# A change to a kernel

A Trainium2 kernel in raw Bass. Each change is traced through the code before it is run; then its result is given, and at the end why.

## The inputs

The reference program's inputs, by name, type and shape:

~~~text
x: float32 [2, 256, 128]
ctx_1024: float32 [2, 512, 128]
mask_BxS2_bf1: bool [2, 512]
mask_BxS2_bk0: bool [2, 512]
L0_attn_Wq: float32 [128, 128]
L0_attn_Aq: float32 [128, 8]
L0_attn_Bq: float32 [8, 128]
L0_attn_Wk: float32 [128, 128]
L0_attn_Ak: float32 [128, 8]
L0_attn_Bk: float32 [8, 128]
L0_attn_Wv: float32 [128, 128]
L0_attn_Av: float32 [128, 8]
L0_attn_Bv: float32 [8, 128]
L0_attn_Wp: float32 [128, 128]
L0_xattn_ln1_s: float32 [128]
L0_xattn_ln1_b: float32 [128]
L0_xattn_lnc_s: float32 [128]
L0_xattn_lnc_b: float32 [128]
L0_xattn_Wq: float32 [128, 1024]
L0_xattn_Wkv: float32 [128, 2048]
L0_xattn_null_kv: float32 [2, 64]
L0_xattn_Wo: float32 [1024, 128]
L0_xattn_lno_s: float32 [128]
L0_xattn_lno_b: float32 [128]
L0_ffn_gate_w: float32 [8, 128]
L0_ffn_balance_bias: float32 [8]
L0_ffn_w1: float32 [8, 256, 128]
L0_ffn_w2: float32 [8, 128, 256]
L1_attn_Wq: float32 [128, 128]
L1_attn_bq: float32 [128]
L1_attn_Wk: float32 [128, 128]
L1_attn_bk: float32 [128]
L1_attn_Wv: float32 [128, 128]
L1_attn_bv: float32 [128]
L1_attn_Wo: float32 [128, 128]
L1_attn_bo: float32 [128]
L1_xattn_Wq: float32 [128, 128]
L1_xattn_bq: float32 [128]
L1_xattn_Wk: float32 [128, 128]
L1_xattn_bk: float32 [128]
L1_xattn_Wv: float32 [128, 128]
L1_xattn_bv: float32 [128]
L1_xattn_Wo: float32 [128, 128]
L1_xattn_bo: float32 [128]
L1_ffn_gate_w: float32 [64, 128]
L1_ffn_gate_b: float32 [64]
L1_ffn_w1: float32 [64, 88, 128]
L1_ffn_w2: float32 [64, 128, 88]
L1_ffn_w3: float32 [64, 88, 128]
L1_ffn_ws1: float32 [176, 128]
L1_ffn_ws2: float32 [128, 176]
L1_ffn_ws3: float32 [176, 128]
~~~

## The kernel

This version passes the check below. Parts that the changes do not touch are left out, as marked.

~~~python
from contextlib import ExitStack
import numpy as np
import concourse.bass as bass
from concourse import mybir
P = 128
B, T, S2 = 2, 256, 512
N = B * T
NT = N // P
H = 16
DH = P // H
XC = 8
XD = 64
E0, F0, K0 = 8, 256, 2
E1, F1, K1, CAP = 64, 88, 6, 64
# ... lines 15 to 22 left out
F32, F16, BF16, U8 = mybir.dt.float32, mybir.dt.float16, mybir.dt.bfloat16, mybir.dt.uint8
ALU = mybir.AluOpType
ACT = mybir.ActivationFunctionType
AX = mybir.AxisListType.X
ds = bass.ds
# ... lines 28 to 34 stand in the diff
    p = np.arange(P)
    c = np.zeros((P, C_ALL), np.float32)
    c[:, C_ID:C_ID + P] = np.eye(P)
    c[:, C_KM:C_KM + 4] = p[:, None] % 32 // DH == np.arange(4)
    slope = np.float32(2.0 ** -0.5 * (2.0 ** -0.5) ** np.arange(H))
    heads = [8 * (i // 4) + i % 4 + 4 * k for i in range(PAIRS_A) for k in range(2)]
    c[:, C_SL:C_SL + 2 * H] = np.repeat(slope[heads], 2)
    c[:, C_QS] = -np.float32(DH ** -0.5) / slope[p // DH]
    j = np.arange(P)
    near = np.where(j[None] <= p[:, None], j[None] - p[:, None], 1e34)
    c[:, C_REL:C_REL + BLK] = np.concatenate([near, j[None] - p[:, None] - P, near], 1)
    c[:, C_SUM:C_SUM + P] = p[:, None] == p[None] // 64 * 64 + 32 + np.where(p[None] % 64 < 32, p[None] % 32 // DH, 0)
# ... lines 47 to 53 stand in the diff
    g[:, G_ID:G_ID + P] = np.eye(P)
    g[:, G_SLOT:G_SLOT + E1 * CAP] = np.arange(E1 * CAP)[None] // E1 + 1
    return c, g
def decoder(nc, x, ctx, mask_x0, mask_x1, consts, halfs, cols, rows, gate_rows, lora, w_a0, w_x0, wq_t_x0, wo_x0, null_kv,
            gate0, w_e0, w_a1, w_x1, w_out, gate1, w13_e1, w2_e1, ws13, ws2, out):
    with ExitStack() as stack:
        def sb(name, shape, dt=F32):
            return stack.enter_context(nc.sbuf_tensor(name, shape, dt))
        def sem(name):
            return stack.enter_context(nc.semaphore(name))
        ps = stack.enter_context(nc.psum_tensor("ps", [P, 8, 512], F32))
        PT_BANK, O_BANK, Y_BANK = 4, 6, 7
        cs = sb("cs", [P, C_ALL])
        hs = sb("hs", [P, G_ALL], F16)
        vec = sb("vec", [P, len(COLS)])
        row = sb("row", [P, len(ROWS), P])
        grow = sb("grow", [P, E0 + E1])
        ident = cs[:, C_ID:C_ID + P]
        ident16 = hs[:, G_ID:G_ID + P]
# ... lines 73 to 77 left out
        WRING = 4
# ... lines 79 to 82 left out
        g1w = sb("g1w", [P, E1])
# ... lines 84 to 86 left out
        RING = 4
        w13r = sb("w13r", [P, RING, 4, F1])
        w2r = sb("w2r", [F1, RING, 2, P])
        mask_words = sb("mask_words", [P, 2, B, S2 // 4], mybir.dt.uint32)
        maskb = mask_words[:].bitcast(U8)
        X = sb("X", [P, NT, P])
        XB = sb("XB", [P, NT, P])
        R = sb("R", [P, NT, P])
# ... lines 95 to 101 stand in the diff
        QT = sb("QT", [P, N])
        OT = sb("OT", [P, N])
        VM = sb("VM", [P, 4, 8, 4, VW])
        region = sb("region", [P, 8192])
        def part_of(buffer, first, **sizes):
            names = " ".join(sizes)
            width = int(np.prod(list(sizes.values())))
            return buffer[:, first:first + width].rearrange(f"p ({names}) -> p {names}", **sizes)
# ... lines 110 to 125 left out
        zh = sb("zh", [P, P], F16)
        region2 = sb("region2", [P, 5120])
        KM = part_of(region2, 3072, r=4, c=N)
        KX = part_of(region2, 0, r=4, c=N)
# ... lines 130 to 133 left out
        TR = tuple(part_of(region, 4104 + 1024 * i, t=4, q=T) if i < HR - 1 else part_of(region2, 4096, t=4, q=T)
                   for i in range(HR))
        KC = part_of(region2, 0, i=2, s=S2)
        QC = part_of(region2, 1024, i=2, q=T)
        VC = part_of(region2, 1536, i=3, t=4, d=P)
        OC = sb("OC", [P, XC, T])
        OC_late = (part_of(CN[:].rearrange("p t d -> p (t d)"), 0, c=4, q=T), part_of(region2, 3072, c=4, q=T))
# ... lines 141 to 150 left out
        PNT = sb("PNT", [H, N])
# ... lines 152 to 175 left out
        EX = part_of(CNf, 0, t=NT, e=E1)
        SC = part_of(CNf, 256, t=NT, e=E1)
        SB = part_of(CNf, 512, t=NT, e=E1 + 2)
        T8 = sb("T8", [P, NT, 8])
        MARK = 1e38
        RP = sb("RP", [P, NT, E1 + 2])
        SEL = part_of(npf, 256, t=NT, e=E1)
        SELh = sb("SELh", [P, NT, E1], F16)
        WT = part_of(npf, 512, t=NT, e=E1)
        XH = sb("XH", [P, NT, P], F16)
        XL = sb("XL", [P, NT, P], F16)
        QS = sb("QS", [P, NT, E1], F16)
        PH = region[:].bitcast(F16).rearrange("p (t s e) -> p t s e", t=NT, s=CAP)
        XBT = part_of(region2, 0, e=E1, s=CAP)
        e0f = e0w[:].rearrange("p e k f -> p (e k f)")
        ZG = part_of(e0f[0:F1, :], 0, k=2, n=N)
        ZH = part_of(e0f[0:F1, :], 1024, k=2, n=N)
# ... lines 193 to 199 stand in the diff
            small = sem("load_small")
            late = sem("load_late")
            x = sem("load_x")
            consts = sem("load_consts")
            halfs = sem("load_halfs")
            lora = sem("load_lora")
            w_a0 = sem("load_w_a0")
            ctx = sem("load_ctx")
# ... lines 208 to 246 left out
        ring_full = tuple(sem(f"weights_in_{r}") for r in range(4))
        X0_FULL = 16 * 2 * XC // WRING
# ... lines 249 to 302 left out
        A0_STEPS = tuple(range(16)) + 3 * (None,)
        L1_STEPS = tuple(range(16, 32)) + 2 * (None,) + tuple(range(32, 48)) + 3 * (None,)
        def run_pairs(eng, pair, ahead=0):
            for t in range(RING):
                pair(t, t)
            with eng.Fori(1, PAIRS // RING - ahead) as i:
                for r in range(RING):
                    pair(RING * i + r, r)
            for t in range(PAIRS - RING * ahead, PAIRS + 2):
                pair(t, t % RING)
        def known(t):
            return isinstance(t, int)
# ... lines 315 to 325 left out
        class e1:
# ... lines 327 to 332 left out
            queue = sem("e1_queue")
            parts = sem("e1_parts")
            onehot = sem("e1_onehot")
            gather_ps = sem("e1_gather_ps")
            gather_act = sem("e1_gather_act")
# ... lines 338 to 345 stand in the diff
            hg = sem("e1_hg")
            y = sem("e1_y")
            ys = sem("e1_ys")
            added = sem("e1_added")
        PAIRS = E1 // 2
        block = stack.enter_context(nc.Block())
        @block.sync
        def _(sp):
            sp.dma_start(lora_sb[:], lora).then_inc(ld.lora, 16)
            sp.dma_start(X[:], x.rearrange("(t p) d -> p t d", p=P)).then_inc(ld.x, 16)
            sp.dma_start(cs[:, 0:C_NH], consts[:, 0:C_NH]).then_inc(ld.consts, 16)
            sp.dma_start(wa0[:], w_a0).then_inc(ld.w_a0, 16)
            sp.dma_start(hs[:, 0:G_SLOT], halfs[:, 0:G_SLOT]).then_inc(ld.halfs, 16)
            sp.dma_start(nkv[:], null_kv).then_inc(ld.small, 16)
            sp.dma_start(cs[:, C_NH:], consts[:, C_NH:]).then_inc(ld.small, 16)
            sp.dma_start(wqt, wq_t_x0).then_inc(ld.wo_all, 16)
            sp.dma_start(wo_all[:], wo_x0).then_inc(ld.wo_all, 16)
            sp.dma_start(vec[:], cols).then_inc(ld.small, 16)
            sp.dma_start(row[:], rows.broadcast_to([P, len(ROWS), P])).then_inc(ld.small, 16)
            sp.dma_start(grow[:], gate_rows.broadcast_to([P, E0 + E1])).then_inc(ld.small, 16)
            sp.dma_start(mask_words[:, 0], mask_x0.broadcast_to([P, B, S2 // 4])).then_inc(ld.small, 16)
            sp.dma_start(mask_words[:, 1], mask_x1.broadcast_to([P, B, S2 // 4])).then_inc(ld.small, 16)
            sp.dma_start(wout[:], w_out).then_inc(ld.late, 16)
            sp.dma_start(g0w[:], gate0).then_inc(ld.late, 16)
            sp.dma_start(wa1[:], w_a1).then_inc(ld.late, 16)
            sp.dma_start(wx1[:], w_x1).then_inc(ld.late, 16)
            sp.dma_start(g1w[:], gate1).then_inc(ld.late, 16)
            sp.dma_start(ws13_sb[:], ws13).then_inc(ld.late, 16)
            sp.dma_start(ws2_sb[:], ws2).then_inc(ld.late, 16)
            sp.dma_start(hs[:, G_SLOT:], halfs[:, G_SLOT:]).then_inc(ld.late, 16)
            for u in range(WRING):
                sp.dma_start(x0ring[:, u], w_x0[u]).then_inc(ring_full[u], 16)
            sp.dma_start(e0w[:], w_e0).then_inc(ld.late, 16)
            for u in range(WRING, UNITS):
# ... lines 380 to 396 stand in the diff
                sp.dma_start(tiles_out[:, 2 * half:2 * half + 2], X[:, 2 * half:2 * half + 2]).then_inc(stored, 16)
            sp.wait_ge(stored, 32)
        @block.gpsimd
        def _(pool):
            nc.gpsimd.memset(zh[:], 0.0).then_inc(const_ready, 1)
# ... lines 402 to 418 left out
            def based(b, n, which):
# ... lines 420 to 422 left out
                nc.gpsimd.tensor_tensor(XB[:, tiles], X[:, tiles],
                                        base[:, which, :].unsqueeze(1).broadcast_to([P, 2, P]),
# ... lines 425 to 436 left out
            for v in range(2 * UNITS):
# ... lines 438 to 445 left out
                if v < 2 * UNITS - 2:
                    for q in range(2):
                        last = nc.gpsimd.tensor_scalar(SR[:, v % HR, q, 0:S2], SR[:, v % HR, q, 0:S2], XI[:, v % HR, q:q + 1],
                                                       None, ALU.mult)
                    last.then_inc(x0.probs, 1)
                nc.gpsimd.tensor_tensor(PNN[:, 2 * b:2 * b + 2, h:h + 1], SR[:, v % HR, :, S2:SW],
                                        XI[:, v % HR, :].unsqueeze(2), ALU.mult).then_inc(x0.null_p, 1)
# ... lines 453 to 459 left out
                if v == 4:
                    pool.wait_ge(ln_done, normed(nm.A0_1))
                    pool.wait_ge(ld.small, SMALL)
                    nc.gpsimd.tensor_tensor(XB[:], X[:], row[:, 1, :].unsqueeze(1).broadcast_to([P, NT, P]),
# ... lines 464 to 485 left out
        def _(pe):
            def turn(k, n=None, bank=Y_BANK, tiles=range(NT), first=0):
                for i, t in enumerate(tiles):
                    if n is not None:
                        pe.wait_ge(ln_done, normed(n, i + 1))
                    last = nc.tensor.transpose(ps[:, bank, first + i * P:first + (i + 1) * P], k[:, t, :], ident)
                last.then_inc(turned, 1)
            def score(g):
                stage, (b, pair, r), bank = stage_of(g), place_of(g), 2 * (g % 2)
# ... lines 495 to 502 left out
                if stage == A1:
                    for c in range(T // W):
                        for k in range(2):
                            rows = slice(64 * pair + 32 * k, 64 * pair + 32 * k + 32)
                            if c:
                                shown = keys[rows, r, b * T + W * (c - 1):b * T + W * (c + 1)]
                            else:
                                shown = keys[rows, r, b * T:b * T + W].unsqueeze(1).broadcast_to([32, 2, W])
                            last = nc.tensor.matmul(
                                ps[W * (c % 2):W * (c % 2) + W, bank + k, (c // 2) * P:(c // 2 + 1) * P],
                                QT[rows, b * T + c * W:b * T + (c + 1) * W], shown, start=True, stop=True)
                            if c == T // W - 1:
                                last.then_inc(att.scores, 1)
                else:
                    for q in range(2):
                        for k in range(2):
                            rows = slice(64 * pair + 32 * k, 64 * pair + 32 * k + 32)
                            last = nc.tensor.matmul(ps[:, bank + k, q * P:q * P + (q + 1) * P],
                                                    QT[rows, b * T + q * P:b * T + (q + 1) * P],
                                                    keys[rows, r, b * T:b * T + (q + 1) * P], start=True, stop=True)
                            if q == 1:
                                last.then_inc(att.scores, 1)
            def flip(g):
                for k in range(2):
# ... lines 527 to 529 left out
                    for j in range(2 if stage_of(g) == A1 else 3):
                        last = nc.tensor.transpose(ps[:, PT_BANK + k, j * P:(j + 1) * P],
                                                   SRA[:, g % RING_A, k, j * P:(j + 1) * P], ident)
                    last.then_inc(att.flipped, 1)
            def attend(g):
                stage, j, (b, pair, r) = stage_of(g), seq_of(g), place_of(g)
# ... lines 536 to 545 left out
                for c in range(T // W if stage == A1 else 2):
                    for k in range(2):
# ... lines 548 to 552 left out
                        last = nc.tensor.matmul(
                            ps[64 * k:64 * k + VW, O_BANK, pair * T + span.start:pair * T + span.stop],
                            v[:, 2 * pair + k, :], PTA[:, g % RING_A, k, probs],
# ... lines 556 to 566 left out
            def sums(j):
                pe.wait_ge(att.heads_out, j + 1)
                for i in range(4):
                    last = nc.tensor.transpose(ps[:, Y_BANK, i * P:(i + 1) * P], OS[:, i // 2, i % 2 * P:(i % 2 + 1) * P],
                                               ident)
                last.then_inc(att.sums, 1)
            def spread(j):
                pe.wait_ge(att.inverse, 2 * j + 2)
                for i in range(4):
                    last = nc.tensor.transpose(ps[:, Y_BANK, i * P:(i + 1) * P],
                                               RX[:, i, :], ident)
# ... lines 578 to 628 left out
            def project_q(u, bank=J_BANK, first=0):
                b = u // XC
                pe.wait_ge(ring_full[u % WRING], 16 * (u // WRING + 1))
                nc.tensor.matmul(ps[:, bank, first:first + T], x0ring[:, u % WRING, 0, :], XT[:, b * T:(b + 1) * T],
                                 start=True, stop=True).then_inc(x0.q_ps, 1)
            def project_k(u, bank=J_BANK):
                b = u // XC
                pe.wait_ge(ring_full[u % WRING], 16 * (u // WRING + 1))
# ... lines 637 to 644 left out
            def x0_score(u):
                pe.wait_ge(x0.q, u + 1)
                pe.wait_ge(x0.k, u + 1)
                for q in range(2):
                    for k in range(2):
                        if u and q == 0:
                            pe.wait_ge(x0.neg, 2 * u - 1 + k)
                        rows = slice(XD * k, XD * k + XD)
                        nc.tensor.matmul(ps[:, S_BANK + 2 * k + q, :], QC[rows, u % 2, q * P:(q + 1) * P],
                                         KC[rows, u % 2, :], start=True, stop=True).then_inc(x0.scores, 1)
# ... lines 655 to 810 left out
            def shared_keys():
                for t in range(NT):
                    last = nc.tensor.transpose(ps[:, PT_BANK, t * P:(t + 1) * P], C[:, 4 * (t // 2) + t % 2, :], ident)
                last.then_inc(turned, 1)
                for b in range(B):
                    for t in range(4):
                        last = nc.tensor.matmul(ps[:, PT_BANK + 1, b:b + 1], C[:, 4 * b + t, :], mean_col[:],
                                                start=(t == 0), stop=(t == 3))
                last.then_inc(x1m.mean_ps, 1)
            def window_queries(b):
# ... lines 821 to 824 left out
                nc.tensor.matmul(ps[:, Y_BANK if b else PT_BANK, 0:T], wa1[:, 0, :], part,
# ... lines 826 to 851 left out
            nc.tensor.matmul(ps[:, PT_BANK + 1, B:2 * B], wx1[:, 2, :], MC[:], start=True, stop=True).then_inc(x1m.value_ps, 1)
# ... lines 853 to 858 left out
            for k in range(3):
                value = MVB[:, k - 1:k] if k else vec[:, 6:7]
                last = nc.tensor.matmul(ps[:, PT_BANK, k * P:(k + 1) * P], value.broadcast_to([P, P]),
# ... lines 862 to 953 left out
            for t in range(NT):
                last = nc.tensor.matmul(ps[:, 4, t * E1:(t + 1) * E1], XT[:, t * P:(t + 1) * P], g1w[:],
# ... lines 956 to 961 left out
            pe.wait_ge(e1.sel, SEL_DONE)
            for t in range(NT):
                for j in range(t + 1):
                    g = G_CUM if j == t else G_ONE
# ... lines 966 to 971 stand in the diff
                    nc.tensor.matmul(ps[:, O_BANK, t * P:(t + 1) * P], ZH[:, k, t * P:(t + 1) * P], ws2_sb[:, k, :],
                                     start=(t == 0 and k == 0), stop=False, skip_group_check=True)
            pe.wait_ge(e1.parts, 2)
            for g in range(8):
                for t in range(NT):
                    if t == 0:
                        pe.wait_ge(e1.onehot, g + 1)
                    if t == 0 and g >= 4:
                        pe.wait_ge(e1.gather_act, g - 3)
                    for part in (XH, XL):
                        last = nc.tensor.matmul(ps[:, g % 4, :], part[:, t, :],
                                                PH[:, t, 8 * g:8 * g + 8, :].rearrange("p s e -> p (s e)"),
                                                start=(t == 0 and part is XH), stop=(t == NT - 1 and part is XL))
                last.then_inc(e1.gather_ps, 1)
            pe.wait_ge(e1.gather_act, 8)
# ... lines 987 to 1001 stand in the diff
                                                start=True, stop=True)
                    last.then_inc(e1.hidden, 1)
                if not known(t) or 1 <= t < PAIRS + 1:
                    q, rr = 1 - p, (r - 1) % RING
                    pe.wait_ge(e1.hg, t)
                    if not known(t) or t >= 3:
                        pe.wait_ge(e1.ys, t - 2)
                    for k in range(2):
                        last = nc.tensor.matmul(ps[k * CAP:(k + 1) * CAP, 4 + q, 0:P], HG[:, q, k * CAP:(k + 1) * CAP],
                                                w2r[:, rr, k, :], start=True, stop=True)
# ... lines 1012 to 1017 stand in the diff
                    last.then_inc(e1.added, 1)
# ... lines 1019 to 1025 stand in the diff
                if stage == A1:
                    act.wait_ge(att.neg, g + 1)
                    act.wait_ge(att.flipped, 2 * (g - RING_A) + 2)
                else:
                    act.wait_ge(att.peak, g + 1 - (16 if stage == X1 else 0))
                for k in range(2):
                    scale = -(2.0 ** (-(8 * pair + 4 * k + r + 1) / 2)) if stage == A0 else -1.0
# ... lines 1033 to 1038 left out
            def flip_out(g):
# ... lines 1040 to 1042 left out
                for k in range(2):
                    act.wait_ge(att.flipped, 2 * g + k + 1)
                    nc.scalar.copy(PTA[:, g % RING_A, k, 0:w], ps[:, PT_BANK + k, 0:w]).then_inc(att.flip_act, 1)
# ... lines 1046 to 1052 left out
            def heads_out(j):
                act.wait_ge(att.heads, PAIRS_A * (j + 1))
                nc.scalar.copy(OS[:].rearrange("p s q -> p (s q)"), ps[:, O_BANK, :]).then_inc(att.heads_out, 1)
            def values(j, src):
# ... lines 1057 to 1062 left out
                else:
                    act.wait_ge(const_ready, 3)
                    first = VM[:, 0, 4 * b + (1 if stage == A0 else 0), 0, 0:1].offset
                    cells = bass.AP(VM, first, [[VM_ROW, P], [VM_ROW // 4 + DH, 4], [VW, n], [1, DH]])
                nc.scalar.copy(cells, src.rearrange("p (w r d) -> p r w d", r=4, d=DH)).then_inc(att.vm, 1)
            def queries(j, src):
# ... lines 1069 to 1071 left out
                if stage == A0:
                    ins = nc.scalar.mul(part, src, cs[:, C_QS:C_QS + 1])
# ... lines 1074 to 1077 left out
            def turn_out(n, dst, src):
                act.wait_ge(turned, n)
                nc.scalar.copy(dst, src).then_inc(turned_out, 1)
# ... lines 1081 to 1084 left out
            def null_scores(b, bank, first):
                act.wait_ge(x0.sn_ps, b + 1)
                nc.scalar.mul(SN[:, 2 * b:2 * b + 2], ps[:, bank, first:first + 2 * H].rearrange("p (t h) -> p t h", t=2),
                              -H ** -0.5).then_inc(x0.sn, 1)
            def q_out(u, bank=6, first=0):
                act.wait_ge(x0.q_ps, u + 1)
                nc.scalar.mul(QC[:, u % 2, :], ps[:, bank, first:first + T], -H ** -0.5).then_inc(x0.q, 1)
            def k_out(u, bank=6):
                act.wait_ge(x0.k_ps, u + 1)
                nc.scalar.copy(KC[:, u % 2, :], ps[:, bank, :]).then_inc(x0.k, 1)
# ... lines 1095 to 1101 left out
            def v_out(u, bank=6):
                act.wait_ge(x0.v_ps, u + 1)
                nc.scalar.copy(VC[:, u % 3].rearrange("p t d -> p (t d)"), ps[:, bank, :]).then_inc(x0.v, 1)
            def x0_flip_out(v):
                act.wait_ge(x0.flipped, 2 * v + 2)
                if v >= HR:
                    act.wait_ge(x0.heads, v // 2 - 1)
                nc.scalar.copy(TR[v % HR][:, 2:4, :].rearrange("p t q -> p (t q)"), ps[:, 5, :]).then_inc(x0.flip_act, 1)
            turn_out(1, XT[:], ps[:, Y_BANK, :])
            queries(0, ps[:, PT_BANK, 0:T])
            values(0, ps[:, Y_BANK, 0:T])
            def between_a0(t):
                if t == 1:
                    act.wait_ge(x0.nvo_ps, 1)
                    nc.scalar.copy(nvo[:], ps[0:H, Y_BANK, 0:P])
                    nc.scalar.copy(WN[:], ps[:, Y_BANK, P:P + H]).then_inc(x0.nvo, 1)
# ... lines 1118 to 1121 left out
                if t == 7 or t == 9:
# ... lines 1123 to 1125 left out
                    nc.scalar.activation(CNT[:, k * S2:(k + 1) * S2], ps[:, Y_BANK, :], ACT.Identity, bias=vec[:, 3:4],
# ... lines 1127 to 1141 left out
            for u in range(UNITS):
# ... lines 1143 to 1148 left out
                if u == 10:
                    act.wait_ge(x0.pnt_ps, 1)
                    nc.scalar.copy(PNT[:, 0:T], ps[0:H, 6, T:2 * T]).then_inc(x0.pnt, 1)
                if u == 15:
                    turn_out(6, XT[:, 0:T], ps[:, 6, 0:T])
                if u >= 1:
                    x0_flip_out(2 * u - 2)
# ... lines 1156 to 1159 left out
                if u >= 1:
                    x0_flip_out(2 * u - 1)
                if u + 1 < UNITS:
                    v_out(u + 1)
                if u == 10:
                    act.wait_ge(x0.out, 1)
                    nc.scalar.copy(XN[:, 0:2, :].rearrange("p t d -> p (t d)"), ps[:, 6, 0:T]).then_inc(x0.out_copied, 1)
# ... lines 1167 to 1176 left out
            x0_flip_out(2 * UNITS - 2)
            silu(1)
            x0_flip_out(2 * UNITS - 1)
            act.wait_ge(x0.pnt_ps, 2)
            nc.scalar.copy(PNT[:, T:2 * T], ps[0:H, 6, 0:T]).then_inc(x0.pnt, 1)
            silu(2)
            silu(3)
            turn_out(7, CT[:], ps[:, PT_BANK, :])
            act.wait_ge(x1m.mean_ps, 1)
            nc.scalar.copy(MC[:], ps[:, PT_BANK + 1, 0:B]).then_inc(x1m.mean, 1)
# ... lines 1187 to 1190 left out
            for n in range(E0, 2 * E0):
# ... lines 1192 to 1195 left out
                if n == E0 + 5:
                    queries(2, ps[:, PT_BANK, 0:T])
# ... lines 1198 to 1225 left out
            attention(L1_STEPS, between_l1)
            heads_out(5)
            turn_out(14, XT[:, T:2 * T], ps[:, Y_BANK, 0:T])
            act.wait_ge(e1.low, 1)
            for t in range(NT):
# ... lines 1231 to 1236 stand in the diff
                act.wait_ge(e1.gather_ps, g + 1)
                nc.scalar.copy(XBT[:, :, 8 * g:8 * g + 8].rearrange("p e s -> p s e"),
                               ps[:, g % 4, :].rearrange("p (s e) -> p s e", s=8)).then_inc(e1.gather_act, 1)
# ... lines 1240 to 1249 stand in the diff
                    nc.scalar.activation(GG[:, p, :], ps[0:F1, 2 + p, 0:2 * CAP], ACT.Silu).then_inc(e1.silu, 1)
                if not known(t) or 1 <= t < PAIRS + 1:
                    q = 1 - p
                    act.wait_ge(e1.y, t)
                    if not known(t) or t >= 3:
                        act.wait_ge(e1.added, t - 2)
                    nc.scalar.copy(YS[:, q, :], ps[:, 4 + q, 0:P]).then_inc(e1.ys, 1)
            run_pairs(act, pair)
        @block.vector
        def _(dve):
# ... lines 1260 to 1272 left out
            def norm_apply(n, src, dst):
                dve.wait_ge(ln_rstd, n + 1)
                for t in range(NORM_TILES[n]):
                    nc.vector.tensor_scalar(dst[:, t, :], src[:, t, :], mv[:, t, 0:1], rstd[:, t:t + 1],
                                            ALU.subtract, ALU.mult).then_inc(ln_done, 1)
# ... lines 1278 to 1280 left out
            def lows(g):
# ... lines 1282 to 1290 left out
                terms = negrel[:, b, :] if stage == X1 else cs[:, C_REL:C_REL + BLK]
# ... lines 1292 to 1301 left out
                if stage == A0:
                    i = g % PAIRS_A
                    nc.vector.tensor_tensor(NM[:, slot, :], MN[:, slot, :], cs[:, C_SL + 4 * i:C_SL + 4 * i + 4],
                                            ALU.mult).then_inc(att.peak, 1)
# ... lines 1306 to 1313 left out
            def inverted(j):
# ... lines 1315 to 1318 left out
                for u in range(2):
                    last = nc.vector.tensor_copy(
                        RX.rearrange("p s (k u c) -> p (s k) u c", k=2, u=2)[:, :, u, :].rearrange("p s (r d) -> p s r d", d=DH),
                        RZ[:].rearrange("p s k r -> p (s k) r").unsqueeze(3).broadcast_to([P, 8, 4, DH]))
                last.then_inc(att.inverse, 1)
            def divided(j):
                dve.wait_ge(att.spread, j + 1)
                nc.vector.tensor_tensor(OT[:], OS[:].rearrange("p s q -> p (s q)"), ps[:, Y_BANK, :],
                                        ALU.mult).then_inc(att.divided, 1)
# ... lines 1328 to 1337 left out
            def keys(j, src, bias):
                stage, b = j // B, j % B
                dve.wait_ge(att.k_ps, j + 1)
                for r in range(4):
                    dst, mask = (KX if stage == X1 else KM)[:, r, b * T:(b + 1) * T], cs[:, C_KM + r:C_KM + r + 1]
                    if bias is None:
                        nc.vector.tensor_scalar(dst, src, mask, None, ALU.mult).then_inc(att.km, 1)
                    else:
                        nc.vector.tensor_scalar(dst, src, bias, mask, ALU.add, ALU.mult).then_inc(att.km, 1)
            dve.wait_ge(weff_ps, 1)
            dve.wait_ge(ld.w_a0, 16)
            nc.vector.scalar_tensor_tensor(wa0[:], ps[:, 0, 0:3 * P].rearrange("p (k d) -> p k d", k=3), 2.0,
                                           wa0[:], ALU.mult, ALU.add).then_inc(weff, 1)
            dve.wait_ge(ld.consts, 16)
            keys(0, ps[:, O_BANK, 0:T], None)
            def between_a0(t):
                if t == 0:
                    dve.wait_ge(ld.small, SMALL)
                    nc.vector.tensor_scalar(nk2[:], cs[:, C_HALF:C_HALF + 2], nkv[:, 0:1], None, ALU.mult)
                    nc.vector.tensor_scalar(nv16[:].rearrange("p c h -> p (c h)"), cs[:, C_NH:C_NH + XC * H], nkv[:, 1:2],
                                            None, ALU.mult).then_inc(x0.null_w, 1)
                if t == 1:
                    dve.wait_ge(ld.ctx, 16)
                    norm_stats(nm.CN0, C[:, 0:4], EPS_X)
                if t == 2:
                    norm_apply(nm.CN0, C[:, 0:4], CN[:, 0:4])
# ... lines 1364 to 1366 left out
                if t == 5:
                    norm_stats(nm.CN1, C[:, 4:8], EPS_X)
                if t == 6:
                    norm_apply(nm.CN1, C[:, 4:8], CN[:, 4:8])
                if t == 8:
                    nc.vector.tensor_scalar(negpad[:], maskb[:, 0], -BIG, BIG, ALU.mult, ALU.add).then_inc(x0.negpad, 1)
# ... lines 1373 to 1399 left out
            def inverse(v):
# ... lines 1401 to 1404 left out
                if v >= 2 * UNITS - 2:
                    dve.wait_ge(x0.inverse, v + 1)
                    for q in range(2):
                        last = nc.vector.tensor_scalar(SR[:, v % HR, q, 0:S2], SR[:, v % HR, q, 0:S2], XI[:, v % HR, q:q + 1],
                                                       None, ALU.mult)
                    last.then_inc(x0.last_probs, 1)
            def x0_flip_out(v):
                dve.wait_ge(x0.flipped, 2 * v + 1)
                if v >= HR:
                    dve.wait_ge(x0.heads, v // 2 - 1)
                nc.vector.tensor_copy(TR[v % HR][:, 0:2, :].rearrange("p t q -> p (t q)"), ps[:, 4, :]).then_inc(x0.flip_dve, 1)
# ... lines 1416 to 1418 left out
            def affine(b):
                dve.wait_ge(ln_done, normed(nm.OUT_1 if b else nm.OUT_0))
                nc.vector.tensor_tensor(half(R, b), half(XN, b), row[:, 0, :].unsqueeze(1).broadcast_to([P, 2, P]),
                                        ALU.mult).then_inc(x0.affine, 1)
                dve.wait_ge(x0.affine, 2 * b + 1)
                dve.wait_ge(x0.base, 1)
                nc.vector.tensor_tensor(half(R, b), half(R, b), half(XB, b), ALU.add).then_inc(x0.affine, 1)
                dve.wait_ge(x0.affine, 2 * b + 2)
            dve.wait_ge(x0.sn, 1)
            for u in range(UNITS):
# ... lines 1429 to 1434 stand in the diff
                    norm_stats(nm.OUT_0, half(XN, 0), EPS_X)
# ... lines 1436 to 1443 stand in the diff
                    norm_stats(nm.A0_1, half(R, 1), EPS_POST)
                if u >= 1:
                    x0_flip_out(2 * u - 1)
                inverse(2 * u + 1)
# ... lines 1448 to 1463 left out
            def by_expert(a):
                return a.unsqueeze(3).broadcast_to([P, 2, E0, E0])
            def by_rival(a):
                return a.unsqueeze(2).broadcast_to([P, 2, E0, E0])
            def gate_input(b):
                dve.wait_ge(e0.logits, b + 1)
                nc.vector.tensor_tensor(half(Z0, b), ps[:, 6, T:T + 2 * E0].rearrange("p (t e) -> p t e", t=2),
                                        grow[:, 0:E0].unsqueeze(1).broadcast_to([P, 2, E0]), ALU.add).then_inc(e0.route, 1)
            def route(b):
                ez, gs, gt, eq = half(EZ0, b), half(GS0, b), half(GT0, b), half(EQ0, b)
                rk, sg, sm, iv = half(RK0, b), half(SG0, b), half(SM0, b), half(IV0, b)
                dve.wait_ge(e0.ez, b + 1)
                then(nc.vector.tensor_scalar(ez, ez, 1.0, None, ALU.add))
                then(nc.vector.reciprocal(gs, ez))
# ... lines 1478 to 1484 stand in the diff
                then(nc.vector.tensor_reduce(sm, sg, AX, ALU.add))
                then(nc.vector.tensor_scalar(sm, sm, 1e-6, None, ALU.add))
                then(nc.vector.reciprocal(iv, sm))
                then(nc.vector.tensor_tensor(half(comb0, b), sg, iv.unsqueeze(2).broadcast_to([P, 2, E0]), ALU.mult))
            def accumulate(n):
# ... lines 1490 to 1493 left out
                for t in range(2):
                    tile = 2 * b + t
                    last = nc.vector.scalar_tensor_tensor(R[:, tile, :], ps[:, 2 + n % 2, t * P:(t + 1) * P],
                                                          comb0[:, tile, e:e + 1], (R if e else X)[:, tile, :],
                                                          ALU.mult, ALU.add)
                last.then_inc(e0.acc, 1)
            gate_input(0)
            x0_flip_out(2 * UNITS - 2)
            x0_flip_out(2 * UNITS - 1)
# ... lines 1503 to 1518 left out
            nc.vector.tensor_scalar(scaled_bq[:, 0:1], vec[:, 4:5], -DH ** -0.5, None, ALU.mult)
            nc.vector.tensor_scalar(scaled_bq[:, 1:2], vec[:, 7:8], -DH ** -0.5, None, ALU.mult).then_inc(x1m.bias, 1)
            dve.wait_ge(x1m.flag, 1)
            nc.vector.tensor_scalar(peak_limit[:], all_out[:], BIG * 1e6, 1e20, ALU.mult, ALU.add).then_inc(x1m.flag, 1)
            nc.vector.tensor_scalar(keep[:], all_out[:], -1.0, 1.0, ALU.mult, ALU.add).then_inc(x1m.flag, 1)
            accumulate(4)
            dve.wait_ge(x1m.value_ps, 1)
            nc.vector.tensor_scalar(MVB[:], ps[:, PT_BANK + 1, B:2 * B], all_out[:], vec[:, 9:10], ALU.mult,
# ... lines 1527 to 1529 left out
            nc.vector.tensor_scalar(wout[:, 2], wout[:, 2], keep[:], None, ALU.mult).then_inc(x1m.kept, 1)
            accumulate(6)
            dve.wait_ge(x1m.base_ps, 1)
            for k in range(3):
                nc.vector.tensor_tensor(base[:, k, :], ps[:, PT_BANK, k * P:(k + 1) * P], row[:, 3 if k else 2, :],
# ... lines 1535 to 1541 left out
            for n in range(E0, 2 * E0):
                accumulate(n)
                if n == E0 + 1:
                    nc.vector.tensor_scalar(negrel[:], cs[:, C_REL:C_REL + BLK].unsqueeze(1).broadcast_to([P, B, BLK]),
                                            1e20, BIG, ALU.is_ge, ALU.mult).then_inc(x1m.rel, 1)
                if n == E0 + 2:
                    dve.wait_ge(x1m.rel, 1)
                    nc.vector.scalar_tensor_tensor(negrel[:, :, 0:P], shown[:, :, 0:P], BIG, negrel[:, :, 0:P],
                                                   ALU.mult, ALU.add)
                    nc.vector.scalar_tensor_tensor(negrel[:, :, P:BLK], shown, BIG, negrel[:, :, P:BLK],
                                                   ALU.mult, ALU.add).then_inc(x1m.rel, 1)
# ... lines 1553 to 1590 left out
            def each(a):
                return a.unsqueeze(2).broadcast_to([P, NT, E1])
# ... lines 1593 to 1598 left out
            then1(nc.vector.tensor_reduce(MX[:], ps[:, 4, 0:NT * E1].rearrange("p (t e) -> p t e", t=NT), AX, ALU.max))
            nc.vector.tensor_scalar(NMX[:], MX[:], -1.0, None, ALU.mult).then_inc(e1.low, 1)
# ... lines 1601 to 1606 left out
            then1(nc.vector.tensor_tensor(SC[:], EX[:], each(MX[:]), ALU.mult))
            nc.vector.memset(SB[:, :, E1:], MARK)
            then1(nc.vector.tensor_tensor(SB[:, :, 0:E1], SC[:], grow[:, E0:].unsqueeze(1).broadcast_to([P, NT, E1]), ALU.add))
            for t in range(NT):
                last = nc.vector.max(T8[:, t, :], SB[:, t, 0:E1])
# ... lines 1612 to 1617 left out
            then1(nc.vector.tensor_tensor(SEL[:], RP[:, :, 0:E1], SB[:, :, 0:E1], ALU.is_lt))
            then1(nc.vector.tensor_copy(SELh[:], SEL[:]))
            then1(nc.vector.tensor_tensor(WT[:], SEL[:], SC[:], ALU.mult))
            assert chosen[0] == SEL_DONE, chosen
            dve.wait_ge(e1.count_ps, 1)
            nc.vector.tensor_tensor(QS[:], ps[:, 5, 0:NT * E1].rearrange("p (t e) -> p t e", t=NT), SEL[:],
                                    ALU.mult).then_inc(e1.queue, 1)
            dve.wait_ge(e1.z_silu, 1)
            nc.vector.tensor_tensor(ZH[:], ZG[:], ps[0:F1, 2:4, :], ALU.mult).then_inc(e1.z_mult, 1)
            dve.wait_ge(e1.queue, 1)
            dve.wait_ge(ld.late, LATE)
            for g in range(8):
                slots = hs[:, G_SLOT + 8 * E1 * g:G_SLOT + 8 * E1 * (g + 1)].rearrange("p (s e) -> p s e", e=E1)
# ... lines 1631 to 1647 stand in the diff
                    if not known(t) or t >= 2:
# ... lines 1649 to 1657 stand in the diff
            dve.wait_ge(e1.router, 1)
            norm(nm.LAST, R, X, EPS_POST)
def kernel(**inputs):
    import concourse.bacc as bacc
    from concourse.bass_utils import run_bass_kernel_spmd
    def a(name):
        return np.asarray(inputs[name])
    def t(name):
        return a(name).T
    def by_pairs(w):
        rows = np.zeros((2, 2, 64, P), np.float32)
        rows[:, :, 0:32] = w.reshape(2, 2, 32, P)
        return rows.reshape(2, P, P).transpose(1, 0, 2)
    consts, halfs = shape_constants()
    zeros = np.zeros
    arrays = {
        "x": a("x").reshape(N, P),
        "ctx": a("ctx_1024").reshape(B * S2, P),
        "mask_x0": a("mask_BxS2_bf1").view(np.uint32).reshape(1, B, S2 // 4),
        "mask_x1": a("mask_BxS2_bk0").view(np.uint32).reshape(1, B, S2 // 4),
        "consts": consts,
        "halfs": halfs,
        "cols": np.stack([a(n) for n in ("L0_xattn_ln1_s", "L0_xattn_ln1_b", "L0_xattn_lnc_s", "L0_xattn_lnc_b",
                                         "L1_attn_bq", "L1_attn_bk", "L1_attn_bv",
                                         "L1_xattn_bq", "L1_xattn_bk", "L1_xattn_bv")], 1),
        "rows": np.stack([a(n) for n in ("L0_xattn_lno_s", "L0_xattn_lno_b", "L1_attn_bo", "L1_xattn_bo")])[None],
        "gate_rows": np.concatenate([a("L0_ffn_balance_bias"), a("L1_ffn_gate_b")])[None],
        "lora": np.stack([a("L0_attn_Bq"), a("L0_attn_Bk"), a("L0_attn_Bv"),
                          t("L0_attn_Aq"), t("L0_attn_Ak"), t("L0_attn_Av")], 1),
        "w_a0": np.stack([t("L0_attn_Wq"), t("L0_attn_Wk"), t("L0_attn_Wv")], 1),
        "w_x0": np.stack([a("L0_xattn_Wq").reshape(P, XC, P).transpose(1, 0, 2),
                          a("L0_xattn_Wkv")[:, :XC * P].reshape(P, XC, P).transpose(1, 0, 2),
                          a("L0_xattn_Wkv")[:, XC * P:].reshape(P, XC, P).transpose(1, 0, 2)], 2),
        "wq_t_x0": t("L0_xattn_Wq").reshape(XC, P, P).transpose(1, 0, 2),
        "wo_x0": a("L0_xattn_Wo").reshape(XC, P, P).transpose(1, 0, 2),
        "null_kv": np.concatenate([t("L0_xattn_null_kv")] * 2),
        "gate0": t("L0_ffn_gate_w"),
        "w_e0": np.stack([a("L0_ffn_w1").transpose(2, 0, 1),
                          a("L0_ffn_w2").reshape(E0, P, 2, P).transpose(3, 0, 2, 1).reshape(P, E0, F0)], 2),
        "w_a1": np.stack([t("L1_attn_Wq"), t("L1_attn_Wk"), t("L1_attn_Wv"), t("L1_attn_Wo")], 1),
        "w_x1": np.stack([a("L1_xattn_Wq"), a("L1_xattn_Wk"), a("L1_xattn_Wv"), a("L1_xattn_Wo")], 1),
        "w_out": np.stack([by_pairs(t("L0_attn_Wp")), by_pairs(t("L1_attn_Wo")), by_pairs(a("L1_xattn_Wo"))], 1),
        "gate1": t("L1_ffn_gate_w"),
        "w13_e1": np.stack([a("L1_ffn_w1"), a("L1_ffn_w3")], 1).reshape(E1 // 2, 4, F1, P).transpose(0, 3, 1, 2),
        "w2_e1": a("L1_ffn_w2").reshape(E1 // 2, 2, P, F1).transpose(0, 3, 1, 2),
        "ws13": np.stack([a("L1_ffn_ws1"), a("L1_ffn_ws3")]).reshape(4, F1, P).transpose(2, 0, 1),
        "ws2": a("L1_ffn_ws2").reshape(P, 2, F1).transpose(2, 1, 0),
# ... lines 1705 to 1707 left out
    for name, v in arrays.items():
        arrays[name] = v = np.ascontiguousarray(v)
        args.append(nc.dram_tensor(f"in_{name}", v.shape, mybir.dt.from_np(v.dtype), kind="ExternalInput").ap())
    result = nc.dram_tensor("out_0", (N, P), F32, kind="ExternalOutput").ap()
    decoder(nc, *args, result)
    r = run_bass_kernel_spmd(nc, [{f"in_{k}": v for k, v in arrays.items()}], core_ids=[0])
    return np.asarray(r.results[0]["out_0"]).reshape(B, T, P)
~~~

## The check

Each version is built for the chip and then run in the instruction-level simulator with its race detector on. The run must end, and the outputs must be finite and agree with the reference within bounds. A version can fail by a data race, a semaphore race, a deadlock, NaN or inf, wrong values, a read of memory that it has not written, or a refusal by the build. The simulator fills memory that was never written with NaN and refuses most reads of bytes that still belong to an earlier tile.

## Change 1, to the kernel above

~~~diff
--- before.py
+++ after.py
@@ -28,7 +28,8 @@
 COLS = ["ln1_s", "ln1_b", "lnc_s", "lnc_b", "a1_bq", "a1_bk", "a1_bv", "x1_bq", "x1_bk", "x1_bv"]
 ROWS = ["lno_s", "lno_b", "a1_bo", "x1_bo"]
 C_ID, C_KM, C_SL, C_QS, C_REL, C_SUM, C_NH, C_HALF, C_LT = 0, 128, 132, 164, 165, 549, 677, 805, 807
-C_ALL = C_LT + E0 * E0
+C_PLACE = C_LT + E0 * E0
+C_ALL = C_PLACE + 1
 G_CUM, G_ONE, G_ID, G_SLOT = 0, 128, 640, 768
 G_ALL = G_SLOT + E1 * CAP
 def shape_constants():
@@ -47,7 +48,8 @@
     c[:, C_NH:C_NH + XC * H] = (np.arange(H)[None, None] == 2 * np.arange(XC)[None, :, None] + (p // XD)[:, None, None]
                                 ).reshape(P, XC * H)
     c[:, C_HALF:C_HALF + 2] = p[:, None] // XD == np.arange(2)
-    c[:, C_LT:C_ALL] = (np.arange(E0)[None] < np.arange(E0)[:, None]).reshape(1, E0 * E0)
+    c[:, C_PLACE] = p % CAP + 1
+    c[:, C_LT:C_PLACE] = (np.arange(E0)[None] < np.arange(E0)[:, None]).reshape(1, E0 * E0)
     g = np.zeros((P, G_ALL), np.float16)
     g[:, G_CUM:G_CUM + P] = p[:, None] <= j[None]
     g[:, G_ONE:G_ONE + 512] = 1
@@ -95,7 +97,8 @@
         XT = sb("XT", [P, N])
         XN = sb("XN", [P, NT, P])
         XTP = sb("XTP", [P, B, PAD])
-        C = sb("C", [P, 8, P])
+        C_flat = sb("C", [P, 8 * P])
+        C = C_flat[:].rearrange("p (t d) -> p t d", t=8)
         CN = sb("CN", [P, 8, P])
         CNT = sb("CNT", [P, B * S2])
         CT = sb("CT", [P, N])
@@ -193,7 +196,12 @@
         PM = part_of(e0f, 2048, i=RING, n=N)
         GG = sb("GG", [F1, 2, 2 * CAP])
         HG = sb("HG", [F1, 2, 2 * CAP])
-        PW = sb("PW", [P, 2, NT, 2 * CAP])
+        ROW = 3 * N
+        QWT = sb("QWT", [E1, ROW], F16)
+        queue_weight_rows = nc.dram_tensor("queue_weight_rows", (E1, ROW), F16)
+        rows_in = sb("rows_in", [P, ROW // 2])
+        QW = tuple(a[:].bitcast(F16)[:, 2 * first:2 * first + ROW]
+                   for a, first in ((C_flat, 0), (CNT, 0), (region2, 4096), (rows_in, 0)))
         YS = sb("YS", [P, 2, P])
         SMALL, LATE = 7 * 16, 9 * 16
         class ld:
@@ -338,8 +346,9 @@
             zh_ps = sem("e1_zh_ps")
             z_silu = sem("e1_z_silu")
             z_mult = sem("e1_z_mult")
-            pw = sem("e1_pw")
-            pw_t = sem("e1_pw_t")
+            rows_ps = sem("e1_rows_ps")
+            rows = sem("e1_rows")
+            rows_stored = sem("e1_rows_stored")
             pm = sem("e1_pm")
             hidden = sem("e1_hidden")
             silu = sem("e1_silu")
@@ -380,17 +389,32 @@
                 sp.wait_ge(x0.q_ps, u - WRING + 1)
                 sp.wait_ge(x0.v_ps, u - WRING + 1)
                 sp.dma_start(x0ring[:, u % WRING], w_x0[u % XC]).then_inc(ring_full[u % WRING], 16)
+            def load_weights(t, r):
+                if known(t):
+                    pair_13, pair_2 = w13_e1[t], w2_e1[t]
+                else:
+                    pair_13 = w13_e1[ds(t, 1)].rearrange("a p k d -> (a p) k d")
+                    pair_2 = w2_e1[ds(t, 1)].rearrange("a p k d -> (a p) k d")
+                sp.dma_start(w13r[:, r], pair_13).then_inc(ring_full[r], 16)
+                sp.dma_start(w2r[:, r], pair_2).then_inc(ring_full[r], 16)
+            def load_rows(t, r):
+                for k in range(2):
+                    sp.dma_start(QW[r][k * CAP:(k + 1) * CAP, :],
+                                 queue_weight_rows[ds(2 * t + k, 1), :].broadcast_to([CAP, ROW])).then_inc(ring_full[r], 16)
             for r in range(RING):
                 sp.wait_ge(ring_full[r], X0_FULL)
-                sp.dma_start(w13r[:, r], w13_e1[r]).then_inc(ring_full[r], 16)
-                sp.dma_start(w2r[:, r], w2_e1[r]).then_inc(ring_full[r], 16)
+                load_weights(r, r)
+            sp.wait_ge(e1.rows, 2)
+            sp.dma_start(queue_weight_rows[:, :], QWT[:]).then_inc(e1.rows_stored, 16)
+            sp.wait_ge(e1.rows_stored, 16)
+            for r in range(RING):
+                load_rows(r, r)
             with sp.Fori(1, PAIRS // RING) as i:
                 for r in range(RING):
                     sp.wait_ge(e1.y, RING * i + r - RING + 1)
-                    sp.dma_start(w13r[:, r], w13_e1[ds(RING * i + r, 1)].rearrange("a p k d -> (a p) k d")
-                                 ).then_inc(ring_full[r], 16)
-                    sp.dma_start(w2r[:, r], w2_e1[ds(RING * i + r, 1)].rearrange("a p k d -> (a p) k d")
-                                 ).then_inc(ring_full[r], 16)
+                    load_weights(RING * i + r, r)
+                    sp.wait_ge(e1.pm, RING * i + r - RING + 1)
+                    load_rows(RING * i + r, r)
             tiles_out = out.rearrange("(t p) d -> p t d", p=P)
             for half in range(2):
                 sp.wait_ge(ln_done, normed(nm.LAST, 2 * half + 2))
@@ -966,6 +990,11 @@
                     last = nc.tensor.matmul(ps[:, 5, t * E1:(t + 1) * E1], hs[:, g:g + P], SELh[:, j, :],
                                             start=(j == 0), stop=(j == t))
             last.then_inc(e1.count_ps, 1)
+            pe.wait_ge(e1.queue, 1)
+            for t in range(NT):
+                nc.tensor.transpose(ps[0:E1, Y_BANK, t * P:(t + 1) * P], WT[:, t, :], ident)
+                last = nc.tensor.matmul(ps[0:E1, PT_BANK, t * P:(t + 1) * P], QS[:, t, :], ident16, start=True, stop=True)
+            last.then_inc(e1.rows_ps, 1)
             pe.wait_ge(e1.z_mult, 1)
             for t in range(NT):
                 for k in range(2):
@@ -987,15 +1016,9 @@
             def pair(t, r):
                 p = r % 2
                 if not known(t) or t < PAIRS:
-                    pe.wait_ge(e1.pw, t + 1)
-                    if not known(t) or t >= 2:
-                        pe.wait_ge(e1.pm, t - 1)
-                    for k in range(NT):
-                        last = nc.tensor.transpose(ps[:, p, k * P:(k + 1) * P], PW[:, p, k, :], ident)
-                    last.then_inc(e1.pw_t, 1)
                     if not known(t) or t >= 2:
                         pe.wait_ge(e1.hg, t - 1)
-                    pe.wait_ge(ring_full[r], X0_FULL + (((t - r) * (32 // RING) + 32) if not known(t) else 32 * (t // RING + 1)))
+                    pe.wait_ge(ring_full[r], X0_FULL + (((t - r) * (64 // RING) + 64) if not known(t) else 64 * (t // RING + 1)))
                     for k in range(4):
                         last = nc.tensor.matmul(ps[0:F1, 2 + p, k * CAP:(k + 1) * CAP], w13r[:, r, 2 * (k % 2) + k // 2, :],
                                                 XBT[:, ds(2 * t + k % 2, 1), :].rearrange("p e s -> p (e s)"),
@@ -1012,6 +1035,7 @@
                     last.then_inc(e1.y, 1)
                 if not known(t) or t >= 2:
                     pe.wait_ge(e1.ys, t - 1)
+                    pe.wait_ge(e1.pm, t - 1)
                     for k in range(NT):
                         last = nc.tensor.matmul(ps[:, O_BANK, k * P:(k + 1) * P], PM[:, (r - 2) % RING, k * P:(k + 1) * P], YS[:, p, :],
                                                 start=False, stop=False, skip_group_check=True)
@@ -1019,7 +1043,7 @@
             run_pairs(pe, pair)
         @block.scalar
         def _(act):
-            act.dma_start(C[:], ctx.rearrange("(t p) d -> p t d", p=P)).then_inc(ld.ctx, 16)
+            act.dma_start(C, ctx.rearrange("(t p) d -> p t d", p=P)).then_inc(ld.ctx, 16)
             nc.scalar.preload_act_table(ACT.Exp)
             def exps(g):
                 stage, (b, pair, r) = stage_of(g), place_of(g)
@@ -1231,6 +1255,9 @@
                 last = nc.scalar.activation(EX[:, t, :], ps[:, 4, t * E1:(t + 1) * E1], ACT.Exp, bias=NMX[:, t:t + 1],
                                             accum_out=SX[:, t:t + 1])
             last.then_inc(e1.ex, 1)
+            act.wait_ge(e1.rows_ps, 1)
+            nc.scalar.copy(QWT[:, 0:N], ps[0:E1, PT_BANK, :]).then_inc(e1.rows, 1)
+            nc.scalar.copy(QWT[:, N:ROW].bitcast(F32), ps[0:E1, Y_BANK, :]).then_inc(e1.rows, 1)
             act.wait_ge(e1.zh_ps, 1)
             nc.scalar.activation(ZG[:], ps[0:F1, 0:2, :], ACT.Silu).then_inc(e1.z_silu, 1)
             for g in range(8):
@@ -1240,10 +1267,6 @@
             def pair(t, r):
                 p = r % 2
                 if not known(t) or t < PAIRS:
-                    act.wait_ge(e1.pw_t, t + 1)
-                    if not known(t) or t >= 4:
-                        act.wait_ge(e1.added, t - 3)
-                    nc.scalar.copy(PM[:, r, :], ps[:, p, :]).then_inc(e1.pm, 1)
                     act.wait_ge(e1.hidden, t + 1)
                     if not known(t) or t >= 2:
                         act.wait_ge(e1.hg, t - 1)
@@ -1429,6 +1452,8 @@
                 x0_lows(2 * u)
                 if u == 0:
                     divided(1)
+                if u >= 1:
+                    x0_flip_out(2 * u - 2)
                 x0_lows(2 * u + 1)
                 if u == 11:
                     dve.wait_ge(x0.out_copied, 1)
@@ -1436,8 +1461,6 @@
                 if u == 12:
                     affine(0)
                     norm_stats(nm.POST_0, half(R, 0), EPS_POST)
-                if u >= 1:
-                    x0_flip_out(2 * u - 2)
                 inverse(2 * u)
                 if u == 0:
                     resid(1)
@@ -1478,7 +1501,7 @@
                 nc.vector.tensor_tensor(gt, by_rival(gs), by_expert(gs), ALU.is_gt)
                 then(nc.vector.tensor_tensor(eq, by_rival(gs), by_expert(gs), ALU.is_equal))
                 then(nc.vector.tensor_tensor(eq.rearrange("p t a b -> p t (a b)"), eq.rearrange("p t a b -> p t (a b)"),
-                                             cs[:, C_LT:C_ALL].unsqueeze(1).broadcast_to([P, 2, E0 * E0]), ALU.mult))
+                                             cs[:, C_LT:C_PLACE].unsqueeze(1).broadcast_to([P, 2, E0 * E0]), ALU.mult))
                 then(nc.vector.tensor_tensor(gt, gt, eq, ALU.add))
                 then(nc.vector.tensor_reduce(rk, gt, AX, ALU.add))
                 then(nc.vector.scalar_tensor_tensor(sg, rk, K0 - 0.5, gs, ALU.is_lt, ALU.mult))
@@ -1631,17 +1654,8 @@
                 nc.vector.tensor_tensor(PH[:, :, 8 * g:8 * g + 8], slots.unsqueeze(1).broadcast_to([P, NT, 8, E1]),
                                         QS[:].unsqueeze(2).broadcast_to([P, NT, 8, E1]),
                                         ALU.is_equal).then_inc(e1.onehot, 1)
-            def weights(t, p):
-                if not known(t) or t >= 2:
-                    dve.wait_ge(e1.pw_t, t - 1)
-                nc.vector.tensor_tensor(PW[:, p].rearrange("p t (e s) -> p t e s", e=2),
-                                        PH[:, :, :, ds(2 * t, 2)].rearrange("p t s e -> p t e s"),
-                                        WT[:, :, ds(2 * t, 2)].unsqueeze(3).broadcast_to([P, NT, 2, CAP]),
-                                        ALU.mult).then_inc(e1.pw, 1)
             def pair(t, r):
                 p = r % 2
-                if not known(t) or t < PAIRS - 1:
-                    weights(t + 1, 1 - p)
                 if not known(t) or t < PAIRS:
                     dve.wait_ge(e1.hidden, t + 1)
                     dve.wait_ge(e1.silu, t + 1)
@@ -1649,9 +1663,12 @@
                         dve.wait_ge(e1.y, t - 1)
                     nc.vector.tensor_tensor(HG[:, p, :], GG[:, p, :], ps[0:F1, 2 + p, 2 * CAP:4 * CAP],
                                             ALU.mult).then_inc(e1.hg, 1)
-            dve.wait_ge(e1.onehot, 8)
-            weights(0, 0)
-            run_pairs(dve, pair, ahead=1)
+                    if not known(t) or t >= 4:
+                        dve.wait_ge(e1.added, t - 3)
+                    dve.wait_ge(ring_full[r], X0_FULL + (((t - r) * (64 // RING) + 64) if not known(t) else 64 * (t // RING + 1)))
+                    nc.vector.scalar_tensor_tensor(PM[:, r, :], QW[r][:, 0:N], cs[:, C_PLACE:C_PLACE + 1],
+                                                   QW[r][:, N:ROW].bitcast(F32), ALU.is_equal, ALU.mult).then_inc(e1.pm, 1)
+            run_pairs(dve, pair)
             dve.wait_ge(e1.added, PAIRS)
             nc.vector.tensor_tensor(R[:], ps[:, O_BANK, :].rearrange("p (t d) -> p t d", t=NT), X[:],
                                     ALU.add).then_inc(e1.router, 1)
~~~

### Trace

1. Hunks in order.
- Constants: `C_PLACE = C_LT + E0 * E0`, `C_ALL = C_PLACE + 1`. Column `C_PLACE` holds `p % CAP + 1`; the `C_LT` block ends at `C_PLACE`.
- Buffers: `C` becomes a view of `C_flat`. `PW` goes; `QWT`, the DRAM tensor `queue_weight_rows`, `rows_in` and the tuple `QW` come.
- Semaphores: `pw`, `pw_t` go; `rows_ps`, `rows`, `rows_stored` come.
- SP: `load_weights` and `load_rows`, with 64 counts per pair on `ring_full[r]` instead of 32.
- PE: transposes of `WT` to bank 7 and matmuls of `QS` to bank 4; `PW` transposes removed; 64-count waits; a `pm` wait before `added`.
- ACT: the `ctx` DMA into `C`; two copies into `QWT`; the `PM` copy removed.
- DVE: `x0_flip_out(2 * u - 2)` moved ahead of `x0_lows(2 * u + 1)`; the `C_LT` slice renamed; `weights` removed; `PM` built by `scalar_tensor_tensor`; `run_pairs` without `ahead`.

2. Constants. `C_LT` = 807, `C_PLACE` = 871, `C_ALL` = 872. The slice `C_LT:C_PLACE` is 64 wide, as `E0 * E0` needs. The load `cs[:, C_NH:]` carries column 871 on `ld.small`, and DVE passes `ld.small, SMALL` in `between_a0(0)`. The number of DMAs on that semaphore is unchanged.

3. Shapes of `QW`. ROW = 1536 F16 = 3072 bytes = 768 fp32. `C_flat` and `CNT` each have 1024 fp32. `region2` gives F16 8192:9728, which is fp32 4096:4864 of 5120. `XBT` takes 0:4096, so it ends where this slot begins. `rows_in` is exactly 768 fp32. The weight part starts at F16 512 and spans 1024, so `bitcast(F32)` gives 512 elements, 4-byte aligned. SBUF change per partition: +3072 +3072 +4 −4096, about 2 KiB; the total cannot be formed from the printed lines.

4. Are the old users of these slots finished? `region2` 4096: held `KM` (3072:5120) and the last `TR`. `C` is read by `shared_keys`, and `CNT` served the layer-0 keys. The first `load_rows` follows `sp.wait_ge(e1.rows, 2)`, which follows ACT after `rows_ps`, which follows PE after `e1.queue`, which follows DVE after routing. Attention work on the three engines therefore precedes it. Any alias of `CNT` in left-out lines is not visible.

5. Values. `nc.tensor.transpose(ps[0:E1, Y_BANK, ...], WT[:, t, :], ident)`: [128, 64] in, [64, 128] out, fp32 throughout, four tiles filling 512 columns. The matmul with lhsT `QS[:, t, :]` and `ident16` gives QS transposed; both operands are F16, and positions up to 512 are exact in F16. Row e, column t·128+p holds that token's position or weight. `load_rows` puts expert 2t+k on partitions 64k to 64k+63, matching `YS`, written from `ps[k * CAP:(k + 1) * CAP, 4 + q, 0:P]`. The old one-hot compared `QS` with slot s+1; the new scalar is p%64+1. Result: `PM[(k s), token]` = weight where the position matches, the same matrix as before. Tokens beyond capacity match no place in either version.

6. Are `WT` and `QS` complete when PE reads them? PE passes `e1.sel, SEL_DONE`, and the assert on `chosen[0]` stands after the `WT` step. `QS` is covered by `pe.wait_ge(e1.queue, 1)`, whose increment is on the writing instruction.

7. PSUM banks. Bank 4 held the logits, read by ACT (`EX`) and DVE (`MX`). DVE computes `SC` from `EX` before `queue`, so both reads are over, though the exact `ex` wait is left out. Bank 7 was last read by `turn_out(14, ...)`, whose result the logits need. ACT reads banks 4 and 7 after `rows_ps`; PE's next printed writes go to bank 6 and banks 0 to 3, then `y` to banks 4 and 5 after `gather_act, 8`, which ACT issues behind both copies in its FIFO. Each new group opens with `start=True` and closes at once, so a bit clear in bank 4 spoils nothing. The open accumulation in bank 6 is not touched.

8. Could the new block deadlock? DVE: `queue`, then waits `z_silu`. ACT: `rows_ps`, two copies, `zh_ps`, `z_silu`. PE: `count_ps`, waits `queue`, `rows_ps`, then waits `z_mult`. DVE signals `queue` before blocking, so the chain runs. `zh_ps` is raised in left-out PE lines; the printed block between `sel` and `z_mult` does not contain it, apparently placing it earlier.

9. DRAM round trip. The store waits `e1.rows` 2; the loads wait `rows_stored` 16, the full count the Trainium skill's DMA page demands for a DMA reading what another wrote. The source repeats a row, which is allowed; each destination element is named once.

10. `ring_full` counts. X0_FULL = 16·2·8/4 = 64. Slot r after the first four loads: 128. PE at t = 0 waits 64+64 = 128. At t = 17 (i = 4, r = 1): 64 + 16·16 + 64 = 384, and five rounds give 64+320 = 384. At t = 31: 64+28·16+64 = 576 = 64+8·64. DVE uses the same formula.
Can round i+1 counts fill round i? `load_weights(t)` waits `e1.y` ≥ t−3, so `y` of t−4 is done, which PE reached only past its full-count wait on that slot. DVE may still be before its own wait, but the value already stands at that threshold, so no later increment is needed to meet it.

11. Slot reuse. SP rewrites `QW[r]` for t after `pm` ≥ t−3, meaning `PM` of t−4 is built. For t = 4 that is pm ≥ 1. `w13r`/`w2r` use `y` ≥ t−3 as before. `PM[:, r]` at t waits `added` ≥ t−3, the use of t−4; PE reads slot (r−2)%4 after `pm` ≥ t−1, which is `PM` of t−2. At t = 33, r = 1: slot 3 = 31%4, pm ≥ 32, and DVE makes 32.

12. Cycle in the pair loop? DVE at t = 4 needs `added` 1, made in PE trip 2 from `ys` 1 and `pm` 1, and rows of 4, which need `pm` 1. PE at t = 4 needs `hg` 3 and the rows of 4. All point backwards. DVE trips run 0 to 3, 4 to 31, then 32 and 33 do nothing; `weights` and its `onehot` wait leave together, and nobody else reads `PW`.

13. Legality of the new DVE operation: in0 F16, in1 F32, both SBUF from partition 0, an fp32 [P, 1] scalar from partition 0, output SBUF fp32. The start quadrants agree, so the page's hang condition does not arise. ACT writes of `QWT` go to SBUF.

14. The moved flip. At trip u DVE waits `x0.flipped` ≥ 4u−3 before `x0_lows(2u+1)`. The flip of 2u−2 needs probabilities from `inverse(2u−2)`, in the previous trip. `x0_score(u)` needs `neg` up to 2u, also the previous trip. Only if PE put `x0_score(u+1)` ahead of that flip would a cycle form, since that score needs `neg` 2u+2. The PE loop is left out. ACT's printed order takes `x0_flip_out(2u-2)` early in trip u, which fits a PE flip soon after score u. The `heads` threshold u−2 concerns older units. Bank 4 is read by DVE before and after alike.

15. Weighing. Data, counts, banks and slot reuse all agree. The riskiest new access is the broadcast load into `QW` slots borrowed from `C_flat`, `CNT` and `region2`, closed by `sp.wait_ge(e1.rows, 2)` at first and `sp.wait_ge(e1.pm, RING * i + r - RING + 1)` later. What remains is the unseen PE order around the moved flip and unseen aliases. A pass is expected.

Verdict before the run: it passes the check (chance of passing: 82 in 100).

### Result

The version produced NaN or inf.

~~~text
NonfiniteError: QWT has 96 nan elements, 0.09765625%
~~~

## Trying a fix

The message counts NaN in `QWT`: 96 elements, 0.09765625% of 64 × 1536 = 98304. `QWT` is declared F16, but `QWT[:, N:ROW].bitcast(F32)` fills two thirds of each row with fp32 weights, and the store to `queue_weight_rows` reads every 16 bits as F16. The low half of a nonzero fp32 weight is mantissa bits; about one in 32 has all five F16 exponent bits set. With N · K1 = 512 · 6 = 3072 weights that is about 96. The weights themselves are likely sound; the element type that the change chose is the fault. The repair must carry rows as F32 through `QWT`, DRAM and `QW`, with F16 views only for positions. Paired finite F16 positions always form finite fp32 words. Changing `QWT` alone would not be enough.

~~~diff
--- before.py
+++ after.py
@@ -197,9 +197,9 @@
         GG = sb("GG", [F1, 2, 2 * CAP])
         HG = sb("HG", [F1, 2, 2 * CAP])
-        ROW = 3 * N
-        QWT = sb("QWT", [E1, ROW], F16)
-        queue_weight_rows = nc.dram_tensor("queue_weight_rows", (E1, ROW), F16)
-        rows_in = sb("rows_in", [P, ROW // 2])
-        QW = tuple(a[:].bitcast(F16)[:, 2 * first:2 * first + ROW]
+        ROW = N // 2 + N
+        QWT = sb("QWT", [E1, ROW])
+        queue_weight_rows = nc.dram_tensor("queue_weight_rows", (E1, ROW), F32)
+        rows_in = sb("rows_in", [P, ROW])
+        QW = tuple(a[:, first:first + ROW]
                    for a, first in ((C_flat, 0), (CNT, 0), (region2, 4096), (rows_in, 0)))
         YS = sb("YS", [P, 2, P])
@@ -1257,6 +1257,6 @@
             last.then_inc(e1.ex, 1)
             act.wait_ge(e1.rows_ps, 1)
-            nc.scalar.copy(QWT[:, 0:N], ps[0:E1, PT_BANK, :]).then_inc(e1.rows, 1)
-            nc.scalar.copy(QWT[:, N:ROW].bitcast(F32), ps[0:E1, Y_BANK, :]).then_inc(e1.rows, 1)
+            nc.scalar.copy(QWT[:, 0:N // 2].bitcast(F16), ps[0:E1, PT_BANK, :]).then_inc(e1.rows, 1)
+            nc.scalar.copy(QWT[:, N // 2:ROW], ps[0:E1, Y_BANK, :]).then_inc(e1.rows, 1)
             act.wait_ge(e1.zh_ps, 1)
             nc.scalar.activation(ZG[:], ps[0:F1, 0:2, :], ACT.Silu).then_inc(e1.z_silu, 1)
@@ -1667,6 +1667,6 @@
                         dve.wait_ge(e1.added, t - 3)
                     dve.wait_ge(ring_full[r], X0_FULL + (((t - r) * (64 // RING) + 64) if not known(t) else 64 * (t // RING + 1)))
-                    nc.vector.scalar_tensor_tensor(PM[:, r, :], QW[r][:, 0:N], cs[:, C_PLACE:C_PLACE + 1],
-                                                   QW[r][:, N:ROW].bitcast(F32), ALU.is_equal, ALU.mult).then_inc(e1.pm, 1)
+                    nc.vector.scalar_tensor_tensor(PM[:, r, :], QW[r][:, 0:N // 2].bitcast(F16), cs[:, C_PLACE:C_PLACE + 1],
+                                                   QW[r][:, N // 2:ROW], ALU.is_equal, ALU.mult).then_inc(e1.pm, 1)
             run_pairs(dve, pair)
             dve.wait_ge(e1.added, PAIRS)
~~~

Both DMA stages now move 768 fp32 words per row, the same 3072 bytes and the same slots, so space, semaphore counts and order do not change. Positions are at most 512, so no F16 pair forms an fp32 NaN or infinity, and a plain copy without a cast keeps the bits. The new risk is the narrowing bitcast of a slice. Unseen aliases of the borrowed buffers, hidden by the first fault, could still show. Chance of passing: 87 in 100.

The patched version passed the check.

The run confirms that carrying the rows as F32 ends the NaN report, and the whole change then passes; no hunk was tested alone, and the patched version was not run on a chip. The patch only quiets the check: the same bytes move in the same order, and nothing is given up. The cause's "the store to `queue_weight_rows` reads every 16 bits as F16" names a moment that the message does not give. "Changing `QWT` alone would not be enough" was not tried, nor was any dtype other than F32, so the "must" in "The repair must carry rows as F32" is not shown.

## Why change 1 failed

The deciding rule is that the simulator's check tests a tensor's bytes under the dtype of the tensor or view in use, whatever a later reader casts them to; that rule comes from the message and the passing run. Before the change, as far as the printed lines show, the weights stayed in fp32 buffers such as `WT` and `PW`, and F16 tensors held only F16 values. The Trainium skill's DMA page makes copying the default and a cast a matter of differing dtypes. Both ends were F16 and DVE read the weights as F32, so a chip would not be harmed.

The trace in hindsight. Step 3 is right in its numbers but stopped short: "The weight part starts at F16 512 and spans 1024, so `bitcast(F32)` gives 512 elements, 4-byte aligned." It tested size and alignment and assumed that a tensor's declared dtype does not matter once the consumer casts back. Step 9 then followed `sp.dma_start(queue_weight_rows[:, :], QWT[:])` for order and counts only, although that line moves the fp32 bytes under the name F16. Step 15 is therefore false where it says "What remains is the unseen PE order around the moved flip and unseen aliases": the dtype of `QWT` remained too, and it decided the run.

The printed lines were enough to see the risk: the F16 declaration, the `.bitcast(F32)` write, and a check for NaN or inf. The order and counts of steps 9 to 11 needed no repair: the patched version keeps them and passes. The ring counts in step 10 and the growth of about 2 KiB in step 3 recount correctly.

To carry over. When a change packs two dtypes into one buffer through `bitcast`, read every bit pattern under the dtype of each tensor or view through which it is used: fp32 values in an F16 tensor can produce NaN for the checker, while pairs of finite F16 values in an F32 tensor cannot.
